# A change to a kernel

A Trainium2 kernel in Tile for eight cores. Each change is traced through the code before it is run; then its result is given, and at the end why.

## The inputs

From the reference program:

~~~python
kernel_name = 'mk_macaron_d1_jaxref_r8_d07b52'
~~~

The reference program's inputs, by name, type and shape, before any split over the cores:

~~~text
L0_attn_x: bfloat16 [4, 1024, 128]
L0_attn_w_qkv: bfloat16 [128, 384]
L0_attn_w_proj: bfloat16 [128, 128]
L0_ffn_router_w: bfloat16 [128, 14]
L0_ffn_rms_w: bfloat16 [14, 128]
L0_ffn_w1: bfloat16 [14, 128, 256]
L0_ffn_w2: bfloat16 [14, 256, 128]
L0_ffn_rms_w_s: bfloat16 [2, 128]
L0_ffn_w1_s: bfloat16 [2, 128, 256]
L0_ffn_w2_s: bfloat16 [2, 256, 128]
~~~

## The kernel

This version passes the check below.

~~~python
import math
import ml_dtypes
import numpy as np
import concourse.bass as bass
from concourse import mybir
from concourse.libnrt import PhysicalAddress, get_dma_mask_from_physical, logical_to_physical_core_id
F32 = mybir.dt.float32
BF16 = mybir.dt.bfloat16
U32 = mybir.dt.uint32
ACT = mybir.ActivationFunctionType
ALU = mybir.AluOpType
AX = mybir.AxisListType
EPS = 1e-5
RMS_EPS = 1.1920929e-07
GATE_EPS = 1e-9
NODE = 128
CHIP = 8
H, DH = 16, 8
SCALE = DH ** -0.5
def input_shard_spec():
    return {"L0_attn_x": (("core_a", "core_b"), None, None)}
def _bf(a):
    return np.asarray(a, np.float32).astype(ml_dtypes.bfloat16)
def _split3(v):
    v = np.asarray(v, np.float64)
    hi = _bf(v).astype(np.float64)
    mid = _bf(v - hi).astype(np.float64)
    lo = _bf(v - hi - mid).astype(np.float64)
    return hi, mid, lo
def _tables():
    slopes = np.array([2.0 ** (-0.5 * (i + 1)) for i in range(H)]) / SCALE
    hi, mid, lo = _split3(slopes)
    kc = np.zeros((2, 128, 8, 2, 64), np.float32)
    qc = np.zeros((2, 128, 512), np.float32)
    mk = np.zeros((2, 128, 64), np.float32)
    sc = np.zeros((128, 8), np.float32)
    u = np.arange(512)
    for par in range(2):
        tok_own = 2 * u + par
        tok_peer = 2 * u + 1 - par
        for r in range(4):
            for s, tok in enumerate((tok_own, tok_peer)):
                t2 = tok.reshape(8, 64)
                for j in range(3):
                    kc[par, 32 * r + 8 + j, :, s, :] = 8 * (t2 // 8)
                    kc[par, 32 * r + 11 + j, :, s, :] = t2 % 8
            for j in range(2):
                qc[par, 32 * r + 14 + j] = 128 * (u // 64) + 64
        w = np.arange(64)
        ktok = np.concatenate([2 * w + par, 2 * w + 1 - par])
        qtok = 2 * w + par
        mk[par] = (ktok[:, None] <= qtok[None, :])
    for g in range(4):
        for r in range(4):
            h = 4 * g + r
            for j in range(2):
                sc[32 * r + 8 + 3 * j, g] = hi[h]
                sc[32 * r + 9 + 3 * j, g] = mid[h]
                sc[32 * r + 10 + 3 * j, g] = lo[h]
                sc[32 * r + 14 + j, 4 + g] = -(hi, mid)[j][h]
    return kc.reshape(2, 128, 1024), qc, mk, sc
def kernel(tc, ins, outs):
    nc = tc.nc
    x_in = ins["L0_attn_x"]
    out = outs[0]
    kc_np, qc_np, mk_np, sc_np = _tables()
    kc_d = nc.inline_tensor(_bf(kc_np), name="kc_tab")
    qc_d = nc.inline_tensor(_bf(qc_np), name="qc_tab")
    mk_d = nc.inline_tensor(_bf(mk_np), name="mk_tab")
    sc_d = nc.inline_tensor(sc_np, name="sc_tab")
    idf_d = nc.inline_tensor(np.eye(128, dtype=np.float32), name="idf_tab")
    idb_d = nc.inline_tensor(_bf(np.eye(128)), name="idb_tab")
    misc_np = np.zeros((128, 24), np.float32)
    misc_np[:, 0:14] = np.arange(14)[None, :]
    misc_np[:, 16:20] = -0.5
    misc_d = nc.inline_tensor(misc_np, name="misc_tab")
    gd = [nc.dram_tensor("gates_dram%d" % s, [14, n], BF16) for s, n in enumerate((512, 256, 256))]
    par = nc.sync.partition_id() % 2
    with (
        tc.sbuf_pool(name="const", bufs=1) as cp,
        tc.sbuf_pool(name="big", bufs=1) as bp,
        tc.sbuf_pool(name="work", bufs=2) as wp,
        tc.sbuf_pool(name="abuf", bufs=14) as ap_,
        tc.sbuf_pool(name="gbuf", bufs=4) as gp_,
        tc.sbuf_pool(name="pbuf", bufs=6) as pp_,
        tc.psum_pool(name="pz", bufs=3) as pz,
        tc.psum_pool(name="pacc", bufs=1) as pacc,
        tc.psum_pool(name="pm", bufs=1) as pm,
    ):
        xt = bp.tile([128, 4, 128], BF16, name="xt")
        xv = x_in[0].rearrange("(t p two) d -> two p t d", two=2, p=128)
        nc.sync.dma_start(xt[:], xv[bass.ds(par, 1)].squeeze(0))
        rms_b = cp.tile([16, 128], BF16, name="rms_b")
        nc.scalar.dma_start(rms_b[0:2, :], ins["L0_ffn_rms_w_s"][:])
        nc.scalar.dma_start(rms_b[2:16, :], ins["L0_ffn_rms_w"][:])
        idb = cp.tile([128, 128], BF16, name="idb")
        nc.scalar.dma_start(idb[:], idb_d[:])
        w1 = bp.tile([128, 16, 256], BF16, name="w1")
        w2 = bp.tile([128, 16, 2, 128], BF16, name="w2")
        nc.scalar.dma_start(w1[:, 0:2], ins["L0_ffn_w1_s"][:].rearrange("e d f -> d e f"))
        misc = cp.tile([128, 24], F32, name="misc")
        nc.scalar.dma_start(misc[:], misc_d[:])
        idf = cp.tile([128, 128], F32, name="idf")
        nc.scalar.dma_start(idf[:], idf_d[:])
        nc.sync.dma_start(w1[:, 2:6], ins["L0_ffn_w1"][0:4].rearrange("e d f -> d e f"))
        rw_b = cp.tile([128, 14], BF16, name="rw_b")
        nc.scalar.dma_start(rw_b[:], ins["L0_ffn_router_w"][:])
        nc.scalar.dma_start(w2[:, 0:2], ins["L0_ffn_w2_s"][:].rearrange("e (p c) d -> p e c d", c=2))
        for a, b in ((4, 10), (10, 14)):
            nc.sync.dma_start(w1[:, 2 + a:2 + b], ins["L0_ffn_w1"][a:b].rearrange("e d f -> d e f"))
        for a, b in ((0, 4), (4, 10), (10, 14)):
            nc.sync.dma_start(w2[:, 2 + a:2 + b], ins["L0_ffn_w2"][a:b].rearrange("e (p c) d -> p e c d", c=2))
        wqkv = bp.tile([128, 3, 4, 4, 8], BF16, name="wqkv")
        nc.sync.dma_start(wqkv[:], ins["L0_attn_w_qkv"][:].rearrange("d (t g r k) -> d t g r k", t=3, g=4, r=4))
        wpj = bp.tile([128, 128], BF16, name="wpj")
        nc.sync.dma_start(wpj[:], ins["L0_attn_w_proj"][:])
        kc = bp.tile([128, 2, 512], BF16, name="kc")
        nc.sync.dma_start(kc[:], kc_d[:].rearrange("two p (s n) -> two p s n", s=2)[bass.ds(par, 1)].squeeze(0))
        qc = bp.tile([128, 512], BF16, name="qc")
        nc.sync.dma_start(qc[:], qc_d[:][bass.ds(par, 1)].squeeze(0))
        mk = cp.tile([128, 64], BF16, name="mk")
        nc.sync.dma_start(mk[:], mk_d[:][bass.ds(par, 1)].squeeze(0))
        sc = cp.tile([128, 8], F32, name="sc")
        nc.sync.dma_start(sc[:], sc_d[:])
        warm = cp.tile([128, 512], BF16, name="warm")
        nc.vector.memset(warm[:], 0.0)
        tl = cp.tile([128, 8], F32, name="tl")
        nc.vector.memset(tl[:], 0.0)
        nc.scalar.activation(tl[:], tl[:], ACT.Silu)
        def warmup(n):
            for _ in range(n):
                wz = pz.tile([128, 512], F32, name="wz", tag="z")
                nc.tensor.matmul(wz[:], warm[:, 0:128], warm[:], start=True, stop=True)
        rw32 = cp.tile([128, 14], F32, name="rw32")
        rmsT = cp.tile([128, 16], F32, name="rmsT")
        w1s = bp.tile([128, 16, 256], BF16, name="w1s")
        wqa = bp.tile([128, 2, 4, 4, 32], BF16, name="wqa")
        vaug = bp.tile([128, 8, 16, 32], BF16, name="vaug")
        hown = bp.tile([128, 2, 256], BF16, name="hown")
        hpeer = bp.tile([128, 2, 256], BF16, name="hpeer")
        kaug = [bp.tile([128, 2, 512], BF16, name="kaug%d" % g) for g in range(4)]
        qaug = [bp.tile([128, 512], BF16, name="qaug%d" % g) for g in range(4)]
        x1 = bp.tile([128, 4, 128], F32, name="x1")
        x2 = bp.tile([128, 4, 128], F32, name="x2")
        obuf = bp.tile([128, 4, 4, 2, 128], BF16, name="obuf")
        def prep_w1(e, eng):
            eng.tensor_scalar(w1s[:, e], w1[:, e], rmsT[:, e:e + 1], None, ALU.mult)
        def ln_stats(src, n):
            mv = wp.tile([128, n, 2], F32, name="mv%d" % n)
            st = wp.tile([128, n, 6], F32, name="st%d" % n)
            for t in range(n):
                nc.vector.bn_stats(st[:, t], src[:, t])
            for t in range(n):
                nc.vector.bn_aggr(mv[:, t], st[:, t])
            return mv
        class Pre:
            pass
        def g_norm(p, src, n, h32_eng):
            mv = ln_stats(src, n)
            ab = wp.tile([128, 2, n], F32, name="ab%d" % n)
            nc.vector.tensor_scalar(ab[:, 1], mv[:, :, 1], 1.0 + RMS_EPS, RMS_EPS * EPS, ALU.mult, ALU.add)
            pw = wp.tile([128, 2, n], F32, name="pw%d" % n)
            nc.gpsimd.tensor_tensor(pw[:, 1], ab[:, 1], misc[:, 16:16 + n], ALU.pow)
            nc.vector.tensor_scalar(ab[:, 0], mv[:, :, 1], EPS, None, ALU.add)
            nc.gpsimd.tensor_tensor(pw[:, 0], ab[:, 0], misc[:, 16:16 + n], ALU.pow)
            yield
            xs = wp.tile([128, n, 128], F32, name="xs%d" % n)
            for t in range(n):
                nc.vector.tensor_scalar(xs[:, t], src[:, t], mv[:, t, 0:1], pw[:, 1, t:t + 1], ALU.subtract, ALU.mult)
            yield
            tp = pm.tile([128, n, 128], F32, name="tp%d" % n, tag="m")
            for t in range(n):
                nc.tensor.transpose(tp[:, t], xs[:, t], idf[:])
            h16 = wp.tile([128, 128 * n], BF16, name="h16_%d" % n)
            p.h16 = [h16[:, 256 * i:256 * i + 256] for i in range(n // 2)]
            tpf = tp[:].rearrange("p t n -> p (t n)")
            for i in range(n // 2):
                nc.vector.tensor_copy(p.h16[i], tpf[:, 256 * i:256 * i + 256])
            p.h32 = wp.tile([128, 128 * n], F32, name="h32_%d" % n)
            if h32_eng is nc.scalar:
                nc.scalar.activation(p.h32[:], tpf, ACT.Copy)
            else:
                nc.vector.tensor_copy(p.h32[:], tpf)
            p.ir = wp.tile([128, n], F32, name="ir%d" % n)
            nc.vector.tensor_tensor(p.ir[:], pw[:, 0], ab[:, 1], ALU.mult)
            nc.vector.tensor_tensor(p.ir[:], p.ir[:], pw[:, 1], ALU.mult)
        def g_gates(p, n, dram):
            W = lambda shape, dt, name: wp.tile(shape, dt, name="%s_%d" % (name, n))
            lp = pm.tile([128, n, 14], F32, name="lp%d" % n, tag="m")
            for t in range(n):
                nc.tensor.matmul(lp[:, t], p.h32[:, 128 * t:128 * t + 128], rw32[:], start=True, stop=True)
            lg = W([128, n, 14], F32, "lg")
            nc.vector.tensor_tensor(lg[:], lp[:], p.ir[:].unsqueeze(2).to_broadcast([128, n, 14]), ALU.mult)
            m8 = W([128, n, 8], F32, "m8")
            i8 = W([128, n, 8], U32, "i8")
            for t in range(n):
                nc.vector.max(m8[:, t], lg[:, t])
            ee = W([128, n, 2, 14], F32, "ee")
            d = W([128, n, 14], F32, "d")
            nc.vector.tensor_tensor(d[:], lg[:], m8[:, :, 0:1].to_broadcast([128, n, 14]), ALU.subtract)
            for t in range(n):
                nc.vector.max_index(i8[:, t], m8[:, t], lg[:, t])
            yield
            th = W([128, n, 14], F32, "th")
            nc.scalar.activation(th[:], d[:], ACT.Tanh, scale=0.5)
            idx = W([128, n, 2], F32, "idx")
            nc.vector.tensor_copy(idx[:], i8[:, :, 0:2])
            io = misc[:, 0:14].unsqueeze(1).to_broadcast([128, n, 14])
            o1 = W([128, n, 14], F32, "o1")
            o2 = W([128, n, 14], F32, "o2")
            nc.vector.tensor_tensor(o1[:], io, idx[:, :, 0:1].to_broadcast([128, n, 14]), ALU.is_equal)
            nc.vector.tensor_tensor(o2[:], io, idx[:, :, 1:2].to_broadcast([128, n, 14]), ALU.is_equal)
            yield
            nc.vector.tensor_scalar(th[:], th[:], -1.0, 1.0, ALU.mult, ALU.add)
            nc.vector.tensor_tensor(o1[:], o1[:], o2[:], ALU.add)
            rc = W([128, n, 14], F32, "rc")
            nc.vector.reciprocal(rc[:], th[:])
            nc.vector.tensor_scalar(ee[:, :, 0], rc[:], 2.0, -1.0, ALU.mult, ALU.add)
            nc.vector.tensor_tensor(ee[:, :, 1], ee[:, :, 0], o1[:], ALU.mult)
            yield
            sm = W([128, n, 2], F32, "sm")
            nc.vector.tensor_reduce(sm[:], ee[:], AX.X, ALU.add)
            dn = W([128, n], F32, "dn")
            nc.vector.scalar_tensor_tensor(dn[:], sm[:, :, 0], GATE_EPS, sm[:, :, 1], ALU.mult, ALU.add)
            nc.vector.reciprocal(dn[:], dn[:])
            gt = W([128, n, 14], F32, "gt")
            nc.vector.tensor_tensor(gt[:], ee[:, :, 1], dn[:].unsqueeze(2).to_broadcast([128, n, 14]), ALU.mult)
            yield
            gp = pm.tile([14, n, 128], F32, name="gp%d" % n, tag="m")
            for t in range(n):
                nc.tensor.transpose(gp[:, t], gt[:, t], idf[:])
            gT = W([14, 128 * n], BF16, "gT")
            nc.vector.tensor_copy(gT[:], gp[:])
            nc.sync.dma_start(dram[:], gT[:])
            G = W([128, n // 2, 14, 256], BF16, "G")
            for i in range(n // 2):
                nc.sync.dma_start(G[:, i, 0:6], dram[0:6, 256 * i:256 * i + 256].partition_broadcast(128))
                nc.sync.dma_start(G[:, i, 6:14], dram[6:14, 256 * i:256 * i + 256].partition_broadcast(128))
            p.G = [G[:, i] for i in range(n // 2)]
        def run(*gens):
            for g in gens:
                for _ in g:
                    pass
        def new_y():
            return pacc.tile([128, 2, 2, 128], F32, name="y", tag="acc")
        def u_z(k, h16):
            z = pz.tile([128, 2, 2, 256], F32, name="z", tag="z")
            for e in range(2):
                for c in range(2):
                    nc.tensor.matmul(z[:, e, c], w1s[:, 2 * k + e, c::2], h16, start=True, stop=True)
            a = ap_.tile([128, 2, 2, 256], BF16, name="a")
            nc.scalar.activation(a[:], z[:], ACT.Silu)
            return a
        def u_gate(k, G, a, eng):
            if k == 0:
                return a
            a2 = gp_.tile([128, 2, 2, 256], BF16, name="a2")
            gv = G[:, 2 * k - 2:2 * k].unsqueeze(2).to_broadcast([128, 2, 2, 256])
            eng.tensor_tensor(a2[:], a[:], gv, ALU.mult)
            return a2
        def u_y(k, a, y, first):
            for t in range(2):
                for e in range(2):
                    for c in range(2):
                        nc.tensor.matmul(
                            y[:, t], a[:, e, c, 128 * t:128 * t + 128], w2[:, 2 * k + e, c],
                            start=(first and t == 0 and e == 0 and c == 0), stop=(k == 7 and e == 1 and c == 1),
                            skip_group_check=True,
                        )
        def g_attn_h(s):
            mv = ln_stats(x1[:, 2 * s:2 * s + 2], 2)
            va = wp.tile([128, 2], F32, name="va")
            nc.vector.tensor_scalar(va[:], mv[:, :, 1], EPS, None, ALU.add)
            rs = wp.tile([128, 2], F32, name="rs")
            nc.gpsimd.tensor_tensor(rs[:], va[:], misc[:, 16:18], ALU.pow)
            yield
            hn = wp.tile([128, 2, 128], BF16, name="hn")
            for t in range(2):
                nc.vector.tensor_scalar(hn[:, t], x1[:, 2 * s + t], mv[:, t, 0:1], rs[:, t:t + 1], ALU.subtract, ALU.mult)
            yield
            tp = pm.tile([128, 256], BF16, name="tpb", tag="m")
            for t in range(2):
                nc.tensor.transpose(tp[:, 128 * t:128 * t + 128], hn[:, t], idb[:])
            nc.vector.tensor_copy(hown[:, s], tp[:])
        def phys(logical):
            return logical_to_physical_core_id(logical, 0, trn_type="TRN2")
        def engines(src, dst, n, skip=0):
            free = get_dma_mask_from_physical(src, dst)
            got = [e for e in range(16) if free >> e & 1][skip:skip + n]
            assert len(got) == n, (src, dst, free)
            return sum(1 << e for e in got)
        def send_peer(cc, s):
            for arm in tc.SwitchCoreId([mybir.EngineType.Pool], n=NODE):
                me = arm.pa.phys
                base = arm.logical - arm.logical % CHIP
                peer = phys(base + ((arm.logical % CHIP) ^ 1))
                pa = PhysicalAddress.from_phys(peer)
                cc.remote_dma(
                    hpeer[:, s], hown[:, s], remote_sem=cc.sems[s], pid=pa.pnc, routing_id=pa.rid,
                    dma_engine_mask=engines(me, peer, 8),
                )
            cc.wait_inc(cc.sems[s], 8, acquire=[hpeer[:, s]])
        def send_root(cc, s, fin):
            for arm in tc.SwitchCoreId([mybir.EngineType.Pool], n=NODE):
                me = arm.pa.phys
                rank = arm.logical % CHIP
                root = phys(arm.logical - rank)
                pa = PhysicalAddress.from_phys(root)
                for t in range(2):
                    cc.remote_dma(
                        obuf[:, 2 * s + t, rank // 2, rank % 2], fin[:, t], remote_sem=cc.sems[2 + s], pid=pa.pnc, routing_id=pa.rid,
                        dma_engine_mask=engines(me, root, 4, 4 * t),
                    )
                if rank == 0:
                    cc.wait_inc(cc.sems[2 + s], 64, acquire=[obuf[:, 2 * s:2 * s + 2]])
        def ho(s):
            return hown[:, s].rearrange("p (a n) -> p a n", a=4)
        def hp(s):
            return hpeer[:, s].rearrange("p (a n) -> p a n", a=4)
        def do_q(s, g):
            qp = pm.tile([128, 256], F32, name="qp", tag="m")
            nc.tensor.matmul(qp[:], wqa[:, 0, g].rearrange("d r k -> d (r k)"), hown[:, s], start=True, stop=True)
            nc.vector.scalar_tensor_tensor(qaug[g][:, 256 * s:256 * s + 256], qp[:], sc[:, g:g + 1], qc[:, 256 * s:256 * s + 256], ALU.add, ALU.add)
        def do_k(s, g):
            kp = pm.tile([128, 4, 2, 64], F32, name="kp", tag="m")
            wk = wqa[:, 1, g].rearrange("d r k -> d (r k)")
            nc.tensor.matmul(kp[:, :, 0], wk, ho(s), start=True, stop=True)
            nc.tensor.matmul(kp[:, :, 1], wk, hp(s), start=True, stop=True)
            nc.vector.scalar_tensor_tensor(kaug[g][:, s], kp[:].rearrange("p a b n -> p (a b n)"), sc[:, 4 + g:5 + g], kc[:, s], ALU.add, ALU.add)
        def do_v(s):
            wv = wqkv[:, 2].rearrange("d g r k -> d (g r k)")
            vp = pm.tile([128, 4, 16, 8], F32, name="vp", tag="m")
            for i, hx in enumerate((ho(s), hp(s))):
                for b in range(4):
                    nc.tensor.matmul(vp[64 * i:64 * i + 64, b].rearrange("p h k -> p (h k)"), hx[:, b], wv, start=True, stop=True, tile_position=(0, 64 * i))
            nc.vector.tensor_copy(vaug[:, 4 * s:4 * s + 4, :, 0:8].rearrange("p b h k -> p (b h) k"), vp[:].rearrange("p b h k -> p (b h) k"))
        def g_qk(s, gs, first_v=False):
            for n, g in enumerate(gs):
                if not (s and g < 0):
                    do_k(s, g)
                yield
                if first_v and n == 0:
                    do_v(s)
                    yield
        def g_q(s, gs):
            for g in gs:
                do_q(s, g)
                yield
        def s_units(s, gs):
            b = 4 * s
            units = []
            for g in gs:
                for rp in range(2):
                    if s:
                        units.append((rp, 512, [(g, 0, 0, 256, 0), (g, 1, 0, 256, 256)], False))
                        units.append((rp, 512, [(g, 2, 0, 256, 0), (g, 3, 0, 256, 256)], False))
                    units.append((rp, 512, [
                        (g, b, 0, 256, 192), (g, b + 3, 192, 64, 0), (g, b + 2, 128, 64, 64), (g, b + 1, 64, 64, 128),
                        (g, b + 2, 192, 64, 448)], True))
            for rp in range(2):
                units.append((rp, 256, [(gs[0], b + 1, 128, 128, 0), (gs[1], b + 1, 128, 128, 128)], False))
            return units
        def attention(hooks):
            units = []
            for s in range(2):
                for gs in ((0, 1), (2, 3)):
                    us = s_units(s, gs)
                    for n, u in enumerate(us):
                        units.append((s, gs, n, len(us), u))
            accs = {}
            done = {}
            seen = set()
            pend = []
            def pv(item):
                s, gs, n, tot, (rp, wid, pieces, masked), P = item
                if (s, gs[0]) not in accs:
                    pair = pacc.tile([128, 2, 256], F32, name="acc", tag="acc")
                    for n2, g in enumerate(gs):
                        accs[(s, g)] = pair[:, n2]
                for g, kb, q0, w, o in pieces:
                    for i in range(2):
                        r = 2 * rp + i
                        nc.tensor.matmul(
                            accs[(s, g)][32 * r:32 * r + 32, q0:q0 + w], vaug[:, kb, 4 * g + r], P[:, i, o:o + w],
                            start=(s, gs, r) not in seen, stop=(n >= tot - 2),
                            tile_position=(0, 32 * r), skip_group_check=True,
                        )
                        seen.add((s, gs, r))
                if n == tot - 1:
                    for g in gs:
                        ab = wp.tile([128, 256], BF16, name="accs%d" % g)
                        nc.vector.tensor_copy(ab[:], accs[(s, g)])
                        done[(s, g)] = ab
            for i, (s, gs, n, tot, u) in enumerate(units):
                rp, wid, pieces, masked = u
                S = pz.tile([128, 2, 512], F32, name="S", tag="z")
                for g, kb, q0, w, o in pieces:
                    for j in range(2):
                        r = 2 * rp + j
                        ks = kaug[g][32 * r:32 * r + 16, kb // 4, 128 * (kb % 4):128 * (kb % 4) + 128]
                        nc.tensor.matmul(
                            S[:, j, o:o + w], ks, qaug[g][32 * r:32 * r + 16, 256 * s + q0:256 * s + q0 + w],
                            start=True, stop=True, tile_position=(32 * r, 0),
                        )
                P = pp_.tile([128, 2, 512], BF16, name="P")
                nc.scalar.activation(P[:, :, 0:wid], S[:, :, 0:wid], ACT.Exp, scale=SCALE)
                hooks(i, done)
                if masked:
                    v = P[:, :, 0:256].rearrange("p i (a n) -> p i a n", a=4)
                    nc.vector.tensor_tensor(v, v, mk[:].unsqueeze(1).unsqueeze(1).to_broadcast([128, 2, 4, 64]), ALU.mult)
                pend.append((s, gs, n, tot, u, P))
                if len(pend) > 3:
                    pv(pend.pop(0))
            while pend:
                pv(pend.pop(0))
            return done
        def g_out(s, done):
            tp = pm.tile([128, 2, 16, 32], BF16, name="otp", tag="m")
            for t in range(2):
                for g in range(4):
                    nc.tensor.transpose(tp[:, t, 4 * g:4 * g + 4].rearrange("p r k -> p (r k)"), done[(s, g)][:, 128 * t:128 * t + 128], idb[:])
            rec = wp.tile([128, 2, 16, 1], F32, name="rec")
            nc.vector.reciprocal(rec[:], tp[:, :, :, 8:9])
            o_ = wp.tile([128, 2, 16, 8], BF16, name="o_")
            nc.vector.tensor_tensor(o_[:], tp[:, :, :, 0:8], rec[:].to_broadcast([128, 2, 16, 8]), ALU.mult)
            os_ = [o_[:, 0], o_[:, 1]]
            yield
            tq = pm.tile([128, 2, 128], BF16, name="tq", tag="m")
            for t in range(2):
                nc.tensor.transpose(tq[:, t], os_[t].rearrange("p h k -> p (h k)"), idb[:])
            oT = wp.tile([128, 2, 128], BF16, name="oT")
            nc.vector.tensor_copy(oT[:], tq[:])
            yield
            pp = pm.tile([128, 2, 128], F32, name="pp", tag="m")
            for t in range(2):
                nc.tensor.matmul(pp[:, t], oT[:, t], wpj[:], start=True, stop=True)
            nc.vector.tensor_tensor(x2[:, 2 * s:2 * s + 2], pp[:], x1[:, 2 * s:2 * s + 2], ALU.add)
            yield
        def chain(*gens):
            for g in gens:
                yield from g
        nc.gpsimd.memset(obuf[:], 0.0)
        ov = out[:].rearrange("b (t p q) d -> p t b (q d)", t=4, q=2)
        ENG = {mybir.EngineType.Activation, mybir.EngineType.PE, mybir.EngineType.DVE}
        with tc.collective(
            replica_groups=[list(range(8))], shared_outs=[hpeer[:], obuf[:]], sems=4,
        ) as cc:
            p = Pre()
            with tc.manual_schedule(engines=ENG):
                warmup(8)
                rmp = pm.tile([128, 16], BF16, name="rmp", tag="m")
                nc.tensor.transpose(rmp[:], rms_b[:], idb[0:16, 0:16])
                warmup(5)
                nc.vector.tensor_copy(rmsT[:], rmp[:])
                for e in range(4):
                    nc.scalar.activation(w1s[:, e], w1[:, e], ACT.Copy, scale=rmsT[:, e:e + 1])
                nn = g_norm(p, xt, 4, nc.scalar)
                next(nn)
                run(nn)
                a = {}
                seq = [(s, k) for s in range(2) for k in range(8)]
                def z_next():
                    s, k = seq[len(a)]
                    a[(s, k)] = u_z(k, p.h16[s])
                z_next()
                nc.vector.tensor_copy(rw32[:], rw_b[:])
                gg = g_gates(p, 4, gd[0])
                next(gg)
                z_next()
                for e in range(4, 8):
                    prep_w1(e, nc.vector)
                for e in range(8, 16):
                    prep_w1(e, nc.gpsimd)
                next(gg)
                z_next()
                run(gg)
                y = [None, None]
                def y_one(s, k):
                    if k == 0:
                        y[s] = yy[:, s]
                    eng = nc.vector
                    u_y(k, u_gate(k, None if k == 0 else p.G[s], a[(s, k)], eng), y[s], (s, k) == (0, 0))
                yy = new_y()
                z_next()
                y_one(0, 0)
                while len(a) < 10:
                    z_next()
                y_one(1, 0)
                for k in range(1, 8):
                    y_one(0, k)
                    if len(a) < 16:
                        z_next()
                nc.gpsimd.memset(wqa[:], 0.0)
                for t in range(2):
                    nc.gpsimd.tensor_copy(wqa[:, t, :, :, 0:8], wqkv[:, t])
                hA = g_attn_h(0)
                nc.vector.scalar_tensor_tensor(x1[:, 0:2], y[0], 0.5, xt[:, 0:2], ALU.mult, ALU.add)
                y_one(1, 1)
                next(hA)
                y_one(1, 2)
                next(hA)
                y_one(1, 3)
                run(hA)
            send_peer(cc, 0)
            with tc.manual_schedule(engines=ENG):
                nc.gpsimd.memset(vaug[:], 1.0)
                for k in range(4, 8):
                    y_one(1, k)
                    do_q(0, k - 4)
                nc.vector.scalar_tensor_tensor(x1[:, 2:4], y[1], 0.5, xt[:, 2:4], ALU.mult, ALU.add)
                hB = g_attn_h(1)
                next(hB)
                do_k(0, 0)
                next(hB)
                do_v(0)
                run(hB)
                do_k(0, 1)
            send_peer(cc, 1)
            with tc.manual_schedule(engines=ENG):
                p0, p1 = Pre(), Pre()
                state = {}
                def hooks(i, done):
                    if i < 2:
                        do_k(0, 2 + i)
                    elif 3 <= i < 7:
                        do_q(1, i - 3)
                    elif i == 8:
                        do_v(1)
                    elif 9 <= i < 13:
                        do_k(1, i - 9)
                    elif i == 16:
                        state["f"] = chain(g_out(0, done), g_norm(p0, x2[:, 0:2], 2, nc.vector), g_gates(p0, 2, gd[1]))
                    if "f" in state:
                        next(state["f"], None)
                done = attention(hooks)
                run(state["f"])
                f = chain(g_out(1, done), g_norm(p1, x2[:, 2:4], 2, nc.vector), g_gates(p1, 2, gd[2]))
                fin = [wp.tile([128, 2, 128], BF16, name="fin") for _ in range(2)]
                y2 = new_y()
                P2 = (p0, p1)
                held = []
                def flush(item):
                    s, k, a_ = item
                    G = None if k == 0 else P2[s].G[0]
                    u_y(k, u_gate(k, G, a_, nc.vector), y2[:, s], (s, k) == (0, 0))
                    if k == 7:
                        nc.vector.scalar_tensor_tensor(fin[s][:], y2[:, s], 0.5, x2[:, 2 * s:2 * s + 2], ALU.mult, ALU.add)
                for n, (s, k) in enumerate(seq):
                    held.append((s, k, u_z(k, P2[s].h16[0])))
                    next(f, None)
                    if n < 8:
                        lag = 2
                    else:
                        lag = min(n - 6, 5)
                    while len(held) > lag:
                        flush(held.pop(0))
                    if n < 8:
                        next(f, None)
                while held:
                    flush(held.pop(0))
            for s in range(2):
                send_root(cc, s, fin[s])
                for t in range(2 * s, 2 * s + 2):
                    nc.sync.dma_start(ov[:, t], obuf[:, t].rearrange("p b q d -> p b (q d)"))
~~~

## The check

Each version is built for the chip and then run in the instruction-level simulator with its race detector on. The run must end, and the outputs must be finite and agree with the reference within bounds. A version can fail by a data race, a semaphore race, a deadlock, NaN or inf, wrong values, a read of memory that it has not written, or a refusal by the build. The simulator fills memory that was never written with NaN and refuses most reads of bytes that still belong to an earlier tile. Tile gives a tile its slot at its first write; tiles of one tag take their slots in the order in which the code first writes them, while other ready work may be reordered; a deadlock over slots is found when the kernel is built. The race detector takes semaphore waits and drains, with what follows from them, as order. Queue order serves between TensorE's matmuls and transposes, except in the row-tile case below; on another engine it does not order a compute instruction's write after an earlier compute instruction's read, whatever the distance. It also counts as data races, when nothing orders them, two engines on one PSUM bank and 32-partition quadrant, reads included; two matmuls from different row tiles of one tiling mode into one bank and quadrant; and two Pool instructions in which different Q7 cores both read or both write the same 16 partitions, the cores being counted from each operand's start partition. A wait on an engine's compute instruction covers its earlier compute instructions. Most reads of SBUF or PSUM bytes last written under another tensor's name are refused, padding included.

## Change 1, to the kernel above

~~~diff
--- before.py
+++ after.py
@@ -74,7 +74,6 @@
     misc_np[:, 0:14] = np.arange(14)[None, :]
     misc_np[:, 16:20] = -0.5
     misc_d = nc.inline_tensor(misc_np, name="misc_tab")
-    gd = [nc.dram_tensor("gates_dram%d" % s, [14, n], BF16) for s, n in enumerate((512, 256, 256))]
     par = nc.sync.partition_id() % 2
     with (
         tc.sbuf_pool(name="const", bufs=1) as cp,
@@ -82,11 +81,20 @@
         tc.sbuf_pool(name="work", bufs=2) as wp,
         tc.sbuf_pool(name="abuf", bufs=14) as ap_,
         tc.sbuf_pool(name="gbuf", bufs=4) as gp_,
-        tc.sbuf_pool(name="pbuf", bufs=6) as pp_,
+        tc.sbuf_pool(name="pbuf", bufs=10) as pp_,
         tc.psum_pool(name="pz", bufs=3) as pz,
         tc.psum_pool(name="pacc", bufs=1) as pacc,
         tc.psum_pool(name="pm", bufs=1) as pm,
     ):
+        tl = cp.tile([128, 8], F32, name="tl")
+        nc.vector.memset(tl[:], 0.0)
+        nc.scalar.activation(tl[:], tl[:], ACT.Silu)
+        warm = cp.tile([128, 512], BF16, name="warm")
+        nc.vector.memset(warm[:], 0.0)
+        vaug = bp.tile([128, 8, 16, 32], BF16, name="vaug")
+        nc.gpsimd.memset(vaug[:], 1.0)
+        obuf = bp.tile([128, 4, 4, 2, 128], BF16, name="obuf")
+        nc.vector.memset(obuf[:], 0.0)
         xt = bp.tile([128, 4, 128], BF16, name="xt")
         xv = x_in[0].rearrange("(t p two) d -> two p t d", two=2, p=128)
         nc.sync.dma_start(xt[:], xv[bass.ds(par, 1)].squeeze(0))
@@ -95,25 +103,23 @@
         nc.scalar.dma_start(rms_b[2:16, :], ins["L0_ffn_rms_w"][:])
         idb = cp.tile([128, 128], BF16, name="idb")
         nc.scalar.dma_start(idb[:], idb_d[:])
+        misc = cp.tile([128, 24], F32, name="misc")
+        nc.sync.dma_start(misc[:], misc_d[:])
         w1 = bp.tile([128, 16, 256], BF16, name="w1")
         w2 = bp.tile([128, 16, 2, 128], BF16, name="w2")
         nc.scalar.dma_start(w1[:, 0:2], ins["L0_ffn_w1_s"][:].rearrange("e d f -> d e f"))
-        misc = cp.tile([128, 24], F32, name="misc")
-        nc.scalar.dma_start(misc[:], misc_d[:])
+        nc.sync.dma_start(w1[:, 2:6], ins["L0_ffn_w1"][0:4].rearrange("e d f -> d e f"))
         idf = cp.tile([128, 128], F32, name="idf")
         nc.scalar.dma_start(idf[:], idf_d[:])
-        nc.sync.dma_start(w1[:, 2:6], ins["L0_ffn_w1"][0:4].rearrange("e d f -> d e f"))
         rw_b = cp.tile([128, 14], BF16, name="rw_b")
         nc.scalar.dma_start(rw_b[:], ins["L0_ffn_router_w"][:])
-        nc.scalar.dma_start(w2[:, 0:2], ins["L0_ffn_w2_s"][:].rearrange("e (p c) d -> p e c d", c=2))
         for a, b in ((4, 10), (10, 14)):
             nc.sync.dma_start(w1[:, 2 + a:2 + b], ins["L0_ffn_w1"][a:b].rearrange("e d f -> d e f"))
+        nc.scalar.dma_start(w2[:, 0:2], ins["L0_ffn_w2_s"][:].rearrange("e (p c) d -> p e c d", c=2))
         for a, b in ((0, 4), (4, 10), (10, 14)):
             nc.sync.dma_start(w2[:, 2 + a:2 + b], ins["L0_ffn_w2"][a:b].rearrange("e (p c) d -> p e c d", c=2))
         wqkv = bp.tile([128, 3, 4, 4, 8], BF16, name="wqkv")
         nc.sync.dma_start(wqkv[:], ins["L0_attn_w_qkv"][:].rearrange("d (t g r k) -> d t g r k", t=3, g=4, r=4))
-        wpj = bp.tile([128, 128], BF16, name="wpj")
-        nc.sync.dma_start(wpj[:], ins["L0_attn_w_proj"][:])
         kc = bp.tile([128, 2, 512], BF16, name="kc")
         nc.sync.dma_start(kc[:], kc_d[:].rearrange("two p (s n) -> two p s n", s=2)[bass.ds(par, 1)].squeeze(0))
         qc = bp.tile([128, 512], BF16, name="qc")
@@ -122,27 +128,21 @@
         nc.sync.dma_start(mk[:], mk_d[:][bass.ds(par, 1)].squeeze(0))
         sc = cp.tile([128, 8], F32, name="sc")
         nc.sync.dma_start(sc[:], sc_d[:])
-        warm = cp.tile([128, 512], BF16, name="warm")
-        nc.vector.memset(warm[:], 0.0)
-        tl = cp.tile([128, 8], F32, name="tl")
-        nc.vector.memset(tl[:], 0.0)
-        nc.scalar.activation(tl[:], tl[:], ACT.Silu)
+        wpj = bp.tile([128, 128], BF16, name="wpj")
+        nc.sync.dma_start(wpj[:], ins["L0_attn_w_proj"][:])
         def warmup(n):
             for _ in range(n):
                 wz = pz.tile([128, 512], F32, name="wz", tag="z")
                 nc.tensor.matmul(wz[:], warm[:, 0:128], warm[:], start=True, stop=True)
-        rw32 = cp.tile([128, 14], F32, name="rw32")
         rmsT = cp.tile([128, 16], F32, name="rmsT")
         w1s = bp.tile([128, 16, 256], BF16, name="w1s")
         wqa = bp.tile([128, 2, 4, 4, 32], BF16, name="wqa")
-        vaug = bp.tile([128, 8, 16, 32], BF16, name="vaug")
         hown = bp.tile([128, 2, 256], BF16, name="hown")
         hpeer = bp.tile([128, 2, 256], BF16, name="hpeer")
         kaug = [bp.tile([128, 2, 512], BF16, name="kaug%d" % g) for g in range(4)]
         qaug = [bp.tile([128, 512], BF16, name="qaug%d" % g) for g in range(4)]
         x1 = bp.tile([128, 4, 128], F32, name="x1")
         x2 = bp.tile([128, 4, 128], F32, name="x2")
-        obuf = bp.tile([128, 4, 4, 2, 128], BF16, name="obuf")
         def prep_w1(e, eng):
             eng.tensor_scalar(w1s[:, e], w1[:, e], rmsT[:, e:e + 1], None, ALU.mult)
         def ln_stats(src, n):
@@ -155,7 +155,7 @@
             return mv
         class Pre:
             pass
-        def g_norm(p, src, n, h32_eng):
+        def g_norm(p, src, n):
             mv = ln_stats(src, n)
             ab = wp.tile([128, 2, n], F32, name="ab%d" % n)
             nc.vector.tensor_scalar(ab[:, 1], mv[:, :, 1], 1.0 + RMS_EPS, RMS_EPS * EPS, ALU.mult, ALU.add)
@@ -176,19 +176,20 @@
             tpf = tp[:].rearrange("p t n -> p (t n)")
             for i in range(n // 2):
                 nc.vector.tensor_copy(p.h16[i], tpf[:, 256 * i:256 * i + 256])
-            p.h32 = wp.tile([128, 128 * n], F32, name="h32_%d" % n)
-            if h32_eng is nc.scalar:
-                nc.scalar.activation(p.h32[:], tpf, ACT.Copy)
-            else:
-                nc.vector.tensor_copy(p.h32[:], tpf)
+            p.n = n
+            p.hi = h16
+            p.lo = wp.tile([128, 128 * n], BF16, name="lo%d" % n)
+            nc.vector.tensor_tensor(p.lo[:], tpf, h16[:], ALU.subtract)
             p.ir = wp.tile([128, n], F32, name="ir%d" % n)
             nc.vector.tensor_tensor(p.ir[:], pw[:, 0], ab[:, 1], ALU.mult)
             nc.vector.tensor_tensor(p.ir[:], p.ir[:], pw[:, 1], ALU.mult)
-        def g_gates(p, n, dram):
+        def g_gates(p):
+            n = p.n
             W = lambda shape, dt, name: wp.tile(shape, dt, name="%s_%d" % (name, n))
             lp = pm.tile([128, n, 14], F32, name="lp%d" % n, tag="m")
             for t in range(n):
-                nc.tensor.matmul(lp[:, t], p.h32[:, 128 * t:128 * t + 128], rw32[:], start=True, stop=True)
+                nc.tensor.matmul(lp[:, t], p.hi[:, 128 * t:128 * t + 128], rw_b[:], start=True, stop=False)
+                nc.tensor.matmul(lp[:, t], p.lo[:, 128 * t:128 * t + 128], rw_b[:], start=False, stop=True)
             lg = W([128, n, 14], F32, "lg")
             nc.vector.tensor_tensor(lg[:], lp[:], p.ir[:].unsqueeze(2).to_broadcast([128, n, 14]), ALU.mult)
             m8 = W([128, n, 8], F32, "m8")
@@ -223,26 +224,13 @@
             dn = W([128, n], F32, "dn")
             nc.vector.scalar_tensor_tensor(dn[:], sm[:, :, 0], GATE_EPS, sm[:, :, 1], ALU.mult, ALU.add)
             nc.vector.reciprocal(dn[:], dn[:])
-            gt = W([128, n, 14], F32, "gt")
-            nc.vector.tensor_tensor(gt[:], ee[:, :, 1], dn[:].unsqueeze(2).to_broadcast([128, n, 14]), ALU.mult)
-            yield
-            gp = pm.tile([14, n, 128], F32, name="gp%d" % n, tag="m")
-            for t in range(n):
-                nc.tensor.transpose(gp[:, t], gt[:, t], idf[:])
-            gT = W([14, 128 * n], BF16, "gT")
-            nc.vector.tensor_copy(gT[:], gp[:])
-            nc.sync.dma_start(dram[:], gT[:])
-            G = W([128, n // 2, 14, 256], BF16, "G")
-            for i in range(n // 2):
-                nc.sync.dma_start(G[:, i, 0:6], dram[0:6, 256 * i:256 * i + 256].partition_broadcast(128))
-                nc.sync.dma_start(G[:, i, 6:14], dram[6:14, 256 * i:256 * i + 256].partition_broadcast(128))
-            p.G = [G[:, i] for i in range(n // 2)]
+            p.gt = W([128, n, 16], F32, "gt")
+            nc.vector.memset(p.gt[:, :, 0:2], 0.5)
+            nc.vector.scalar_tensor_tensor(p.gt[:, :, 2:16], ee[:, :, 1], 0.5, dn[:].unsqueeze(2).to_broadcast([128, n, 14]), ALU.mult, ALU.mult)
         def run(*gens):
             for g in gens:
                 for _ in g:
                     pass
-        def new_y():
-            return pacc.tile([128, 2, 2, 128], F32, name="y", tag="acc")
         def u_z(k, h16):
             z = pz.tile([128, 2, 2, 256], F32, name="z", tag="z")
             for e in range(2):
@@ -251,22 +239,27 @@
             a = ap_.tile([128, 2, 2, 256], BF16, name="a")
             nc.scalar.activation(a[:], z[:], ACT.Silu)
             return a
-        def u_gate(k, G, a, eng):
-            if k == 0:
-                return a
-            a2 = gp_.tile([128, 2, 2, 256], BF16, name="a2")
-            gv = G[:, 2 * k - 2:2 * k].unsqueeze(2).to_broadcast([128, 2, 2, 256])
-            eng.tensor_tensor(a2[:], a[:], gv, ALU.mult)
-            return a2
-        def u_y(k, a, y, first):
+        flip = [0]
+        def u_ye(k, a):
+            pool, tag = ((pacc, "acc"), (pm, "m"))[flip[0] % 2]
+            flip[0] += 1
+            ye = pool.tile([128, 2, 2, 128], F32, name="ye", tag=tag)
             for t in range(2):
                 for e in range(2):
                     for c in range(2):
                         nc.tensor.matmul(
-                            y[:, t], a[:, e, c, 128 * t:128 * t + 128], w2[:, 2 * k + e, c],
-                            start=(first and t == 0 and e == 0 and c == 0), stop=(k == 7 and e == 1 and c == 1),
-                            skip_group_check=True,
+                            ye[:, t, e], a[:, e, c, 128 * t:128 * t + 128], w2[:, 2 * k + e, c],
+                            start=(t == 0 and e == 0 and c == 0), stop=(c == 1), skip_group_check=True,
                         )
+            return ye
+        def u_prod(k, ye, gt, acc):
+            gv = gt[:, :, 2 * k:2 * k + 2].unsqueeze(3).to_broadcast([128, 2, 2, 128])
+            if k == 0:
+                nc.vector.tensor_tensor(acc[:], ye[:], gv, ALU.mult)
+            else:
+                pr = gp_.tile([128, 2, 2, 128], F32, name="pr")
+                nc.vector.tensor_tensor(pr[:], ye[:], gv, ALU.mult)
+                nc.gpsimd.tensor_tensor(acc[:], acc[:], pr[:], ALU.add)
         def g_attn_h(s):
             mv = ln_stats(x1[:, 2 * s:2 * s + 2], 2)
             va = wp.tile([128, 2], F32, name="va")
@@ -350,15 +343,13 @@
             b = 4 * s
             units = []
             for g in gs:
-                for rp in range(2):
-                    if s:
-                        units.append((rp, 512, [(g, 0, 0, 256, 0), (g, 1, 0, 256, 256)], False))
-                        units.append((rp, 512, [(g, 2, 0, 256, 0), (g, 3, 0, 256, 256)], False))
-                    units.append((rp, 512, [
-                        (g, b, 0, 256, 192), (g, b + 3, 192, 64, 0), (g, b + 2, 128, 64, 64), (g, b + 1, 64, 64, 128),
-                        (g, b + 2, 192, 64, 448)], True))
-            for rp in range(2):
-                units.append((rp, 256, [(gs[0], b + 1, 128, 128, 0), (gs[1], b + 1, 128, 128, 128)], False))
+                if s:
+                    units.append((512, [(g, 0, 0, 256, 0), (g, 1, 0, 256, 256)], False))
+                    units.append((512, [(g, 2, 0, 256, 0), (g, 3, 0, 256, 256)], False))
+                units.append((512, [
+                    (g, b, 0, 256, 192), (g, b + 3, 192, 64, 0), (g, b + 2, 128, 64, 64), (g, b + 1, 64, 64, 128),
+                    (g, b + 2, 192, 64, 448)], True))
+            units.append((256, [(gs[0], b + 1, 128, 128, 0), (gs[1], b + 1, 128, 128, 128)], False))
             return units
         def attention(hooks):
             units = []
@@ -372,17 +363,16 @@
             seen = set()
             pend = []
             def pv(item):
-                s, gs, n, tot, (rp, wid, pieces, masked), P = item
+                s, gs, n, tot, (wid, pieces, masked), P = item
                 if (s, gs[0]) not in accs:
                     pair = pacc.tile([128, 2, 256], F32, name="acc", tag="acc")
                     for n2, g in enumerate(gs):
                         accs[(s, g)] = pair[:, n2]
                 for g, kb, q0, w, o in pieces:
-                    for i in range(2):
-                        r = 2 * rp + i
+                    for r in range(4):
                         nc.tensor.matmul(
-                            accs[(s, g)][32 * r:32 * r + 32, q0:q0 + w], vaug[:, kb, 4 * g + r], P[:, i, o:o + w],
-                            start=(s, gs, r) not in seen, stop=(n >= tot - 2),
+                            accs[(s, g)][32 * r:32 * r + 32, q0:q0 + w], vaug[:, kb, 4 * g + r], P[r // 2][:, r % 2, o:o + w],
+                            start=(s, gs, r) not in seen, stop=(n == tot - 1),
                             tile_position=(0, 32 * r), skip_group_check=True,
                         )
                         seen.add((s, gs, r))
@@ -392,24 +382,24 @@
                         nc.vector.tensor_copy(ab[:], accs[(s, g)])
                         done[(s, g)] = ab
             for i, (s, gs, n, tot, u) in enumerate(units):
-                rp, wid, pieces, masked = u
-                S = pz.tile([128, 2, 512], F32, name="S", tag="z")
+                wid, pieces, masked = u
+                S = [pz.tile([128, 2, 512], F32, name="S", tag="z") for _ in range(2)]
                 for g, kb, q0, w, o in pieces:
-                    for j in range(2):
-                        r = 2 * rp + j
+                    for r in range(4):
                         ks = kaug[g][32 * r:32 * r + 16, kb // 4, 128 * (kb % 4):128 * (kb % 4) + 128]
                         nc.tensor.matmul(
-                            S[:, j, o:o + w], ks, qaug[g][32 * r:32 * r + 16, 256 * s + q0:256 * s + q0 + w],
+                            S[r // 2][:, r % 2, o:o + w], ks, qaug[g][32 * r:32 * r + 16, 256 * s + q0:256 * s + q0 + w],
                             start=True, stop=True, tile_position=(32 * r, 0),
                         )
-                P = pp_.tile([128, 2, 512], BF16, name="P")
-                nc.scalar.activation(P[:, :, 0:wid], S[:, :, 0:wid], ACT.Exp, scale=SCALE)
-                hooks(i, done)
-                if masked:
-                    v = P[:, :, 0:256].rearrange("p i (a n) -> p i a n", a=4)
-                    nc.vector.tensor_tensor(v, v, mk[:].unsqueeze(1).unsqueeze(1).to_broadcast([128, 2, 4, 64]), ALU.mult)
+                P = [pp_.tile([128, 2, 512], BF16, name="P") for _ in range(2)]
+                for j in range(2):
+                    nc.scalar.activation(P[j][:, :, 0:wid], S[j][:, :, 0:wid], ACT.Exp, scale=SCALE)
+                    hooks(2 * i + j, done)
+                    if masked:
+                        v = P[j][:, :, 0:256].rearrange("p i (a n) -> p i a n", a=4)
+                        nc.vector.tensor_tensor(v, v, mk[:].unsqueeze(1).unsqueeze(1).to_broadcast([128, 2, 4, 64]), ALU.mult)
                 pend.append((s, gs, n, tot, u, P))
-                if len(pend) > 3:
+                if len(pend) > 2:
                     pv(pend.pop(0))
             while pend:
                 pv(pend.pop(0))
@@ -439,13 +429,16 @@
         def chain(*gens):
             for g in gens:
                 yield from g
-        nc.gpsimd.memset(obuf[:], 0.0)
         ov = out[:].rearrange("b (t p q) d -> p t b (q d)", t=4, q=2)
-        ENG = {mybir.EngineType.Activation, mybir.EngineType.PE, mybir.EngineType.DVE}
+        ENG = {mybir.EngineType.Activation, mybir.EngineType.PE, mybir.EngineType.DVE, mybir.EngineType.Pool}
         with tc.collective(
             replica_groups=[list(range(8))], shared_outs=[hpeer[:], obuf[:]], sems=4,
         ) as cc:
             p = Pre()
+            accA = bp.tile([128, 2, 2, 128], F32, name="accA")
+            accB = bp.tile([128, 2, 2, 128], F32, name="accB")
+            accF = [accA, accB]
+            seq = [(s, k) for s in range(2) for k in range(8)]
             with tc.manual_schedule(engines=ENG):
                 warmup(8)
                 rmp = pm.tile([128, 16], BF16, name="rmp", tag="m")
@@ -454,60 +447,63 @@
                 nc.vector.tensor_copy(rmsT[:], rmp[:])
                 for e in range(4):
                     nc.scalar.activation(w1s[:, e], w1[:, e], ACT.Copy, scale=rmsT[:, e:e + 1])
-                nn = g_norm(p, xt, 4, nc.scalar)
+                nn = g_norm(p, xt, 4)
                 next(nn)
+                prep_w1(4, nc.vector)
+                prep_w1(5, nc.vector)
                 run(nn)
-                a = {}
-                seq = [(s, k) for s in range(2) for k in range(8)]
+                a = []
                 def z_next():
                     s, k = seq[len(a)]
-                    a[(s, k)] = u_z(k, p.h16[s])
+                    a.append(u_z(k, p.h16[s]))
                 z_next()
-                nc.vector.tensor_copy(rw32[:], rw_b[:])
-                gg = g_gates(p, 4, gd[0])
+                gg = g_gates(p)
                 next(gg)
                 z_next()
-                for e in range(4, 8):
-                    prep_w1(e, nc.vector)
+                prep_w1(6, nc.vector)
+                prep_w1(7, nc.vector)
                 for e in range(8, 16):
                     prep_w1(e, nc.gpsimd)
-                next(gg)
-                z_next()
-                run(gg)
-                y = [None, None]
-                def y_one(s, k):
-                    if k == 0:
-                        y[s] = yy[:, s]
-                    eng = nc.vector
-                    u_y(k, u_gate(k, None if k == 0 else p.G[s], a[(s, k)], eng), y[s], (s, k) == (0, 0))
-                yy = new_y()
-                z_next()
-                y_one(0, 0)
-                while len(a) < 10:
-                    z_next()
-                y_one(1, 0)
-                for k in range(1, 8):
-                    y_one(0, k)
-                    if len(a) < 16:
-                        z_next()
                 nc.gpsimd.memset(wqa[:], 0.0)
                 for t in range(2):
                     nc.gpsimd.tensor_copy(wqa[:, t, :, :, 0:8], wqkv[:, t])
+                z_next()
+                run(gg)
+                for _ in range(4):
+                    z_next()
+                ye = {}
+                def do_ye(n):
+                    ye[n] = u_ye(seq[n][1], a[n])
+                def do_prod(n):
+                    s, k = seq[n]
+                    u_prod(k, ye[n], p.gt[:, 2 * s:2 * s + 2], accF[s])
+                def step(n):
+                    lead = max(2, int(7 - n / 3))
+                    if n + 1 < 16:
+                        do_ye(n + 1)
+                    do_prod(n)
+                    while len(a) < min(16, n + 1 + lead):
+                        z_next()
+                do_ye(0)
+                for n in range(9):
+                    step(n)
+                def fold(s, xin, dst):
+                    nc.vector.tensor_tensor(dst, accF[s][:, :, 0], accF[s][:, :, 1], ALU.add)
+                    nc.vector.tensor_tensor(dst, dst, xin, ALU.add)
+                fold(0, xt[:, 0:2], x1[:, 0:2])
                 hA = g_attn_h(0)
-                nc.vector.scalar_tensor_tensor(x1[:, 0:2], y[0], 0.5, xt[:, 0:2], ALU.mult, ALU.add)
-                y_one(1, 1)
                 next(hA)
-                y_one(1, 2)
+                step(9)
+                step(10)
                 next(hA)
-                y_one(1, 3)
+                step(11)
                 run(hA)
             send_peer(cc, 0)
             with tc.manual_schedule(engines=ENG):
-                nc.gpsimd.memset(vaug[:], 1.0)
-                for k in range(4, 8):
-                    y_one(1, k)
-                    do_q(0, k - 4)
-                nc.vector.scalar_tensor_tensor(x1[:, 2:4], y[1], 0.5, xt[:, 2:4], ALU.mult, ALU.add)
+                for n in range(12, 16):
+                    step(n)
+                    do_q(0, n - 12)
+                fold(1, xt[:, 2:4], x1[:, 2:4])
                 hB = g_attn_h(1)
                 next(hB)
                 do_k(0, 0)
@@ -528,36 +524,42 @@
                         do_v(1)
                     elif 9 <= i < 13:
                         do_k(1, i - 9)
-                    elif i == 16:
-                        state["f"] = chain(g_out(0, done), g_norm(p0, x2[:, 0:2], 2, nc.vector), g_gates(p0, 2, gd[1]))
+                    elif i == 18:
+                        state["f"] = chain(g_out(0, done), g_norm(p0, x2[:, 0:2], 2), g_gates(p0))
                     if "f" in state:
                         next(state["f"], None)
                 done = attention(hooks)
                 run(state["f"])
-                f = chain(g_out(1, done), g_norm(p1, x2[:, 2:4], 2, nc.vector), g_gates(p1, 2, gd[2]))
+                f = chain(g_out(1, done), g_norm(p1, x2[:, 2:4], 2), g_gates(p1))
                 fin = [wp.tile([128, 2, 128], BF16, name="fin") for _ in range(2)]
-                y2 = new_y()
                 P2 = (p0, p1)
                 held = []
-                def flush(item):
-                    s, k, a_ = item
-                    G = None if k == 0 else P2[s].G[0]
-                    u_y(k, u_gate(k, G, a_, nc.vector), y2[:, s], (s, k) == (0, 0))
+                ys = []
+                def fprod(item):
+                    s, k, ye_ = item
+                    u_prod(k, ye_, P2[s].gt, accF[s])
                     if k == 7:
-                        nc.vector.scalar_tensor_tensor(fin[s][:], y2[:, s], 0.5, x2[:, 2 * s:2 * s + 2], ALU.mult, ALU.add)
+                        t_ = wp.tile([128, 2, 128], F32, name="ft")
+                        nc.vector.tensor_tensor(t_[:], accF[s][:, :, 0], accF[s][:, :, 1], ALU.add)
+                        nc.vector.tensor_tensor(fin[s][:], t_[:], x2[:, 2 * s:2 * s + 2], ALU.add)
                 for n, (s, k) in enumerate(seq):
+                    if n == 8:
+                        run(f)
                     held.append((s, k, u_z(k, P2[s].h16[0])))
                     next(f, None)
-                    if n < 8:
-                        lag = 2
-                    else:
-                        lag = min(n - 6, 5)
-                    while len(held) > lag:
-                        flush(held.pop(0))
-                    if n < 8:
-                        next(f, None)
+                    while len(held) > 2:
+                        s_, k_, a_ = held.pop(0)
+                        ys.append((s_, k_, u_ye(k_, a_)))
+                        if len(ys) > 1:
+                            fprod(ys.pop(0))
+                    next(f, None)
                 while held:
-                    flush(held.pop(0))
+                    s_, k_, a_ = held.pop(0)
+                    ys.append((s_, k_, u_ye(k_, a_)))
+                    if len(ys) > 1:
+                        fprod(ys.pop(0))
+                while ys:
+                    fprod(ys.pop(0))
             for s in range(2):
                 send_root(cc, s, fin[s])
                 for t in range(2 * s, 2 * s + 2):
~~~

### Trace

1. Hunks in diff order.
 - `gd` is dropped, so there is no DRAM gate round trip. `pp_` goes from 6 to 10 bufs.
 - `tl`, `warm`, `vaug`, `obuf` and their memsets move to the top; the `obuf` memset moves from Pool to DVE.
 - The DMA order changes; `misc` moves to the sync queue.
 - `g_norm` keeps `p.hi` and a bf16 residue `p.lo` in place of `h32`. `g_gates` does two bf16 matmuls per `t` into `lp` (pm, "m").
 - Gates stay token-major in `p.gt` [128,n,16]; `G`, `gT` and `gp` go.
 - `u_ye` writes `ye` [128,2,2,128] F32 (2 KiB, one bank), alternating (pacc,"acc") and (pm,"m"). `u_prod` multiplies on DVE and adds on Pool into `accA`/`accB`.
 - Attention units cover all four `r`, with two `S` (pz) and two `P` each; the `pend` limit is 2.
 - Pool joins `ENG`. The main loop is rebuilt on `step`, and the tail on `held`/`ys`.

2. PSUM space: pz is 3 × [128,2,512] F32 = 6 banks, pacc 1, pm 1, so 8 of 8. pm and pacc each have exactly one slot. In SBUF, `P` grows by 8 KiB and the accumulators take 4 KiB, while `G_4` (2 × 14336 bytes) and `G_2` go. The total shrinks.

3. Moved memsets: does anyone read `vaug` or `obuf` before the write? `nc.gpsimd.memset(vaug[:], 1.0)` precedes every `do_v`, under the same name. The `obuf` memset precedes `tc.collective`, which lists `obuf` in `shared_outs`. Both Pool writes to `wqa` start at partition 0, so each Q7 core keeps its own 16 partitions.

4. Split router matmul: `p.lo` is `tpf` (PSUM) minus `h16` (SBUF), which is one PSUM input and so legal. `lp[:, t]` gets `start=True`, then `start=False`. Per the Trainium skill on PSUM, the first clears the bank's bits and sets its own columns' bits, so the second adds. The next `t` clears bits but not data, and the earlier group is finished by then. Hi plus lo carries roughly 16 mantissa bits, which makes a routing flip unlikely.

5. `p.gt`: columns 0:2 are set to 0.5 and 2:16 come from the scalar_tensor_tensor, so `gt[:, :, 2*k:2*k+2]` is written for all k from 0 to 7. `u_prod` with k=0 writes `acc` before any Pool add. The `ye` read is on DVE; Pool only touches SBUF `pr` and `acc`, so Pool never meets PSUM.

6. `u_ye` flags: only the first of 8 matmuls has `start=True`. The four (t,e) regions are disjoint columns of one bank, so bits are clear at c=0 (overwrite) and set at c=1 (add). The sums are right.

7. Attention `S`: r=0,1 write the two banks of `S[0]`, r=2,3 those of `S[1]`. Within one unit each row tile has its own bank, so the row tiles of a unit do not share one. With 3 slots, unit 1 takes slot 2, then slot 0 after the first Exp of unit 0, which precedes it on ACT. `P`: at most three units are live, so 6 of 10. `acc`: `start` comes once per (s,gs,r), a different quadrant each, so the groups are independent.

8. Attention hooks: `pv` of unit 5 runs after unit 7 is appended, and hook 18 falls in unit 9, so `done[(0, g)]` exists. `do_k(1,0)` at hook 9 precedes unit 6. These hold.

9. Does a pending `ye` ever sit in pm's single "m" slot while another "m" tile is to be written? `flip` starts at 0, so `ye[n]` is in pacc for even n and pm for odd n. `step(n)` issues `do_ye(n+1)` and then `do_prod(n)`, so after `step(n)` with n even, an unread `ye` occupies pm.

10. First block: `run(gg)` ends all "m" use before `do_ye(0)`. After `step(8)`, `ye[9]` holds pm; `fold` and the first `next(hA)` use no pm. `step(9)` writes `ye[10]` to pacc and `do_prod(9)` frees pm. `step(10)` puts `ye[11]` in pm; the second `next(hA)` only writes `hn`. `step(11)` writes `ye[12]` to pacc and reads `ye[11]`. Then `run(hA)` writes `tpb` into a free slot. This block closes.

11. Second block, n=12: `step(12)` does `do_ye(13)`, odd, into pm "m", then `do_prod(12)`, which reads `ye[12]` in pacc. Next comes `do_q(0, 0)`: `qp = pm.tile([128, 256], F32, name="qp", tag="m")` and its matmul. That first write needs the slot of `ye[13]`, whose only reader is `do_prod(13)` inside `step(13)`, written later.

12. Can `do_prod(13)` go first? It is a DVE instruction, and `do_q` has already placed `nc.vector.scalar_tensor_tensor(qaug[g]..., qp[:], ...)` ahead of it on DVE. The block is `tc.manual_schedule(engines=ENG)` with PE and DVE in `ENG`; its body is not printed, but the name and engine list point to code order on those engines. So the PE matmul for `qp` waits on `do_prod(13)`, which stands behind the DVE add, which waits on `qp`. That is a cycle on one slot. n=14 repeats it: `ye[15]` in pm before `do_q(0, 2)`.

13. Tail: `flip` is 16 on entry, so `ye` 0 goes to pacc. `f` advances twice a trip: `otp`, `tq` at n=0; `pp`, stats at n=1; `xs`, then `tp` and `lp` at n=2. `ye` 1 takes pm at n=3, after which `g_gates` has no "m" tile left. No cycle arises here.

14. Weighing: values, banks and unwritten reads all close. The one fault is the slot cycle at `step(12)` followed by `do_q(0, 0)`, certain if DVE keeps code order and avoidable only if DVE may hoist `do_prod(13)`. It is expected to surface as a deadlock when the kernel is built.

Verdict before the run: it deadlocks (chance of passing: 8 in 100).

### Result

The version deadlocked.

~~~text
concourse.bass_interp.DeadlockException: Deadlock detected!
Tile qp_742 (needed by I-743, InstMatmult from kernel.py::315) is waiting for a slot of tag 'm' of pool 'pm' (bufs=1); all of that tag's slots are held by ye_723.
If the tiles on a line above must be live at the same time, raise bufs= for their tag or give some of them another tag.
Core 0, ins I-744, InstTensorScalarPtr from kernel.py::316 deadlocked waiting for instruction I-743, InstMatmult from kernel.py::315 to complete in instruction I-744
Core 0, ins I-746, InstMatmult from kernel.py::250 deadlocked waiting for instruction I-743, InstMatmult from kernel.py::315 to start in instruction I-746
Core 0, ins I-747, InstMatmult from kernel.py::250 deadlocked waiting for instruction I-746, InstMatmult from kernel.py::250 to start in instruction I-747
Core 0, ins I-748, InstMatmult from kernel.py::250 deadlocked waiting for instruction I-747, InstMatmult from kernel.py::250 to start in instruction I-748
Core 0, ins I-751, InstMatmult from kernel.py::250 deadlocked waiting for instruction I-749, InstMatmult from concourse/kernels
~~~

## Trying a fix

Steps 11 and 12 found it: `qp_742`, needed by I-743, lacks the one slot of `m`, held by `ye_723`, and I-744 waits behind it. Even `n` repeats at 14. Pairing the `do_q` calls after odd steps, where `do_prod(n)` has freed pm, supplies the slot without an extra bank.

~~~diff
--- before.py
+++ after.py
@@ -503,5 +503,7 @@
                 for n in range(12, 16):
                     step(n)
-                    do_q(0, n - 12)
+                    if n % 2:
+                        do_q(0, n - 13)
+                        do_q(0, n - 12)
                 fold(1, xt[:, 2:4], x1[:, 2:4])
                 hB = g_attn_h(1)
~~~

After steps 13 and 15 no `ye` is unread in pm, so both `qp` tiles of a pair can take the slot in turn, and `do_ye(15)` follows the reads of the first pair. All four groups are still projected before attention. PSUM stays at 8 of 8 banks. What remains is a fault hidden so far: a race around the in-place Pool adds, or a routing difference from the split matmul. Neither shows in the code. Chance of passing: 85 in 100.

The patched version passed the check.

The pass confirms that regrouping the four `do_q(0, ...)` calls is enough: the cycles at n=12 and n=14 are both gone, and the tail passed as printed. It cures the fault by order in the code alone. `do_q(0, 0)` and `do_q(0, 2)` now come one step later in code order; the rest of the change stays. The run does not show how close the split router matmul comes to a routing flip, and the patched version was not run on a chip.

## Why change 1 failed

The rule that decides the case is that a tile waits for its first write until its tag's slot is released. It comes from the message; the cycle comes from the order of the code under `manual_schedule`.

Before the change, `y` lived in pacc under "acc" and never occupied "m". `do_q` stood in the same loop, but the tiles of "m" were each read before the code wrote the next one.

On a chip. The build stops while the instructions are being ordered, so no program exists and nothing reaches a chip.

The trace in hindsight. The forecast was right, by the real cause. Steps 9 to 12 decided it, and they hold.

Step 12 rested on the unprinted body of `manual_schedule`. The message shows PE keeping code order; that DVE did not hoist `do_prod(13)` is implied by the deadlock. The repeat at n=14 is sound from the code, but no run reached it alone, since the patched version mends both places at once.

Step 13 found no cycle in the tail, and the patched version passed with the tail untouched. Its count stands: six `f` advances up to n=2, and `ye` 1 in pm at n=3. Also recounted and standing are the 6 of 10 `P` slots in step 7 and unit 5 popped after unit 7 in step 8.

To carry over. When a change puts new tiles on a tag that has one slot, list every tile of that tag between each new tile's write and its last reader in code order; under `manual_schedule`, another tile of the tag first written in that interval closes a cycle when the earlier tile's reader must come after that write, through its data or through the order of an engine. Here the reader of `qp` stood ahead of `do_prod(13)` on DVE.
